# A change to a kernel

A Trainium2 kernel in raw Bass. Each change is traced through the code before it is run; then its result is given, and at the end why.

## The inputs

From the reference program:

~~~python
kernel_name = 'mk_audio_tower_d4_tok_audfeat256_r4_e63757'
~~~

The reference program's inputs, by name, type and shape:

~~~text
x: float32 [32, 256, 64]
L0_tok_w: float32 [5, 1, 64]
L0_tok_b: float32 [64]
L0_tok_gamma: float32 [64]
L0_tok_beta: float32 [64]
L0_tok_alpha: float32 [64]
L0_attn_W_alpha: float32 [64, 64]
L0_attn_W_beta: float32 [64, 64]
L0_attn_W_unary: float32 [64, 64]
L0_attn_b_unary: float32 [64]
L0_attn_W_r: float32 [64, 64]
L0_ffn_router_w: float32 [8, 64]
L0_ffn_w1: float32 [8, 64, 64]
L0_ffn_b1: float32 [8, 64]
L0_ffn_w2: float32 [8, 64, 64]
L0_ffn_b2: float32 [8, 64]
L1_attn_W: float32 [64, 64]
L1_ffn_gamma: float32 [64]
L1_ffn_beta: float32 [64]
L1_ffn_Wr: float32 [64, 8]
L1_ffn_br: float32 [8]
L1_ffn_W1: float32 [8, 64, 128]
L1_ffn_b1: float32 [8, 128]
L1_ffn_W2: float32 [8, 128, 64]
L1_ffn_b2: float32 [8, 64]
L2_attn_ln_gamma: float32 [64]
L2_attn_ln_beta: float32 [64]
L2_attn_W_qkv: float32 [768, 64]
L2_attn_W_gate: float32 [256, 64]
L2_attn_b_gate: float32 [256]
L2_attn_W_final: float32 [64, 256]
L2_attn_b_final: float32 [64]
L2_ffn_w1s: float32 [255, 64]
L2_ffn_b1s: float32 [255]
L2_ffn_w2s: float32 [255, 64, 64]
L2_ffn_b2s: float32 [255, 64]
L3_attn_Q: float32 [8, 64, 64]
L3_attn_E: float32 [8, 64, 64]
L3_ffn_Wq_pk: float32 [64, 512]
L3_ffn_pk_keys: float32 [2, 64, 8, 32]
L3_ffn_Wq: float32 [64, 512]
L3_ffn_keys_table: float32 [32768, 64]
L3_ffn_values_table: float32 [32768, 64]
L3_ffn_Wo: float32 [512, 64]
~~~

## The kernel

This version passes the check below. Parts that the changes do not touch are left out, as marked.

~~~python
from contextlib import ExitStack
import numpy as np
import concourse.bass as bass
from concourse import mybir
ALU = mybir.AluOpType
# ... lines 6 to 11 stand in the diff
GS = 4
GROUPS = SEQS // GS
TOK = GS * T
FB = F + 1
EXPERTS = 8
H2, D2 = 8, 32
NODES = 255
TREE_DEPTH = 7
PER = 8
HEADS = 8
KEYS = 64
TOPK = 16
CHUNKS = KEYS * KEYS // 128
# ... lines 25 to 30 stand in the diff
    return {
        "ident": (128, 128), "mean128": (128, 128), "off_diag": (128, 128), "upper": (128, 128),
        "causal": (128, 128),
        "tok_w": (128, TAPS * F), "tok_b": (128, F), "tok_gamma": (128, F), "tok_beta": (128, F),
        "tok_alpha": (128, F),
        "wa": (F, F), "wb": (F, F), "wu": (FB, F), "wr": (F, F),
        "m0_router": (FB, EXPERTS), "m0_w1": (FB, EXPERTS * F), "m0_w2": (128, EXPERTS * F),
# ... lines 38 to 48 left out
def lay_out(inp):
# ... lines 50 to 86 left out
    pack = np.zeros((128, sum(c for _, c in cols.values())), f)
    at = 0
    for name, (nr, nc_) in cols.items():
        assert d[name].shape == (nr, nc_), (name, d[name].shape)
        pack[:nr, at:at + nc_] = d[name]
        at += nc_
    x = np.concatenate([np.zeros((SEQS, 1, F), f), inp["x"], np.zeros((SEQS, 2, F), f)], 1)
    win = np.stack([x[:, k:k + 2 * T:2, :] for k in range(TAPS)], 2)
# ... lines 95 to 101 stand in the diff
        for p in range(2):
            head[h, p * DK:(p + 1) * DK, 64 + p * KEYS:64 + (p + 1) * KEYS] = inp["L3_ffn_pk_keys"][p, :, h, :].T
        head[h, :, 192:256] = inp["L3_ffn_Wq"][:, h * F:(h + 1) * F]
        head[h, :, 256:320] = inp["L3_ffn_Wo"][h * F:(h + 1) * F, :]
    table = np.concatenate([inp["L3_ffn_keys_table"], inp["L3_ffn_values_table"]], 1)
    table = table.reshape(HEADS, CHUNKS, 128, 2 * F).transpose(0, 2, 1, 3).reshape(HEADS, 128, CHUNKS * 2 * F)
    sel = np.zeros((2, KEYS, CHUNKS, 2, KEYS), f)
    for c in range(CHUNKS):
# ... lines 110 to 116 stand in the diff
class Memory:
    pass
def spread(ap, axis, n):
    ap = ap.unsqueeze(axis)
    shape = list(ap.shape)
    shape[axis] = n
    return ap.to_broadcast(shape)
def chain_of(eng, sem):
    count = [0]
    def link(ins):
        count[0] += 1
        ins.then_inc(sem, 1)
        eng.wait_ge(sem, count[0])
    return link
class Norm:
    def __init__(self, m, name, src, dst, turned, bank=0, eps=LN_EPS):
        self.m, self.src, self.dst, self.turned, self.bank, self.eps = m, src, dst, turned, bank, eps
        self.var, self.std = m.sem(f"{name}_var"), m.sem(f"{name}_std")
        if turned is not None:
            self.normed, self.inps, self.ready = (m.sem(f"{name}_{x}") for x in ("normed", "turned_in_psum", "turned"))
    def dve_normalize(self, v, link):
# ... lines 138 to 144 left out
        v.tensor_scalar(m.var[:], m.moments[:, :, 1], self.eps, None, ALU.add).then_inc(self.var, 1)
# ... lines 146 to 159 left out
    def act_copy(self, a):
        a.wait_ge(self.inps, 1)
        a.copy(self.turned[0:F, :], self.m.ps[0:F, self.bank, :]).then_inc(self.ready, 1)
def layer0_tokens(nc, m, g):
    loaded, parts, sums, var, std, own = (m.sem("tok_" + x) for x in (
        "window_loaded", "partial_moments", "moments_in_psum", "var", "std", "dve"))
    with nc.Block() as block:
        @block.sync
        def _(sp):
            sp.dma_start(m.window[:].rearrange("p b k -> p (b k)"), m.dram["win"][g]).then_inc(loaded, 16)
        @block.vector
        def _(v):
            link = chain_of(v, own)
            v.wait_ge(loaded, 16)
# ... lines 174 to 184 left out
            v.tensor_tensor(m.small[:, GS:2 * GS], m.small[:, GS:2 * GS], m.moments[:, :, 1], ALU.add).then_inc(parts, 1)
# ... lines 186 to 189 left out
            v.tensor_scalar(m.var[:], m.var[:], TOK_EPS, None, ALU.add).then_inc(var, 1)
# ... lines 191 to 201 left out
        def _(pe):
            pe.wait_ge(parts, 1)
            pe.matmul(m.ps[:, 0, 0:2 * GS], m.w["mean128"], m.small[:, 0:2 * GS], start=True, stop=True).then_inc(sums, 1)
        @block.scalar
        def _(a):
            a.wait_ge(var, 1)
            a.activation(m.std[:], m.var[:], ACT.Sqrt).then_inc(std, 1)
def layer0_attention(nc, m, g):
    norm = Norm(m, "l0a", m.h, m.n, m.nT)
    proj, copied, scored, masked, mixed, mixed_sb, out, own = (m.sem("l0a_" + x) for x in (
        "projected", "projections_copied", "scores", "scores_masked", "mixed", "mixed_copied", "out", "dve"))
    aT, bT = m.big[0:F, 0, :], m.big[0:F, 1, :]
    un, sT, mixT = m.big[:, 2, 0:GS * F], m.big[:, 3, :], m.big[0:F, 4, :]
    with nc.Block() as block:
        @block.tensor
        def _(pe):
# ... lines 218 to 225 left out
            for b in range(GS):
                at = slice(b * T, (b + 1) * T)
# ... lines 228 to 230 left out
            for b in range(GS):
                at = slice(b * T, (b + 1) * T)
# ... lines 233 to 239 left out
        def _(a):
            norm.act_root(a)
            norm.act_copy(a)
            a.wait_ge(proj, 1)
            a.copy(aT, m.ps[0:F, 1, :]).then_inc(copied, 1)
            a.copy(bT, m.ps[0:F, 2, :]).then_inc(copied, 1)
            a.wait_ge(mixed, 1)
            a.copy(mixT, m.ps[0:F, 5, :]).then_inc(mixed_sb, 1)
        @block.vector
        def _(v):
# ... lines 250 to 260 left out
def mixture(nc, m, which):
# ... lines 262 to 267 left out
    logits, shifted, exped, hidden, acted, out, folded, own = (m.sem(f"{name}_{x}") for x in (
# ... lines 269 to 272 left out
    with nc.Block() as block:
        @block.tensor
        def _(pe):
# ... lines 276 to 294 left out
        def _(a):
            if which:
                first.act_root(a)
            norm.act_root(a)
            norm.act_copy(a)
            a.wait_ge(shifted, 1)
            a.activation(tmp, tmp, ACT.Exp).then_inc(exped, 1)
            for u in range(units):
                a.wait_ge(hidden, u + 1)
                a.activation(act[:, u, :], m.ps[:, 2 + u % 2, :], ACT.Gelu).then_inc(acted, 1)
# ... lines 305 to 342 left out
    proj, copied, scored, maxed, exped, turned, turned_sb, out, own = (m.sem("l1a_" + x) for x in (
        "projected", "projection_copied", "scores", "max", "exp", "probs_turned", "probs_copied", "out", "dve"))
    xT, p, pT = m.big[0:F, 0, :], m.big[:, 1, :], m.big[:, 2, :]
    mx, total = m.small[:, 0:GS], m.small[:, GS:2 * GS]
    scale = F ** -0.5
# ... lines 348 to 394 left out
def layer2_attention(nc, m, g):
    norm = Norm(m, "l2a", m.h, m.n, m.nT, bank=0)
    norm2 = Norm(m, "l2a_own", m.n, m.n2, m.mT, bank=1)
    proj, copied, gated, scored, maxed, exped, vready, mixed, ogated, out, own = (m.sem("l2a_" + x) for x in (
        "projected", "projections_copied", "gate_tanh", "scores", "max", "exp", "values_scaled", "mixed", "gated",
        "out", "dve"))
    qT, kT, gT, og = m.big[:, 0:2, :], m.big[:, 2:4, :], m.big[:, 4:6, :], m.big[:, 6:8, :]
    scale = D2 ** -0.5
    pr = m.probs
    mx, total, rinv = (m.small[:, 16 * i:16 * (i + 1)] for i in range(3))
    with nc.Block() as block:
# ... lines 406 to 449 left out
        def _(a):
# ... lines 451 to 457 left out
            for pair in range(2):
                a.wait_ge(maxed, pair + 1)
                for i in range(16):
                    r, b, s = i // 4, i // 2 % 2, i % 2
                    a.activation(pr[:, pair, r, b, s, :], m.ps[:, 4 * pair + r, (i % 4) * T:(i % 4 + 1) * T], ACT.Exp,
                                 bias=m.l2max[:, pair, i:i + 1], scale=scale,
                                 accum_out=m.l2sum[:, pair, i:i + 1]).then_inc(exped, 1)
        @block.vector
        def _(v):
# ... lines 467 to 485 left out
            for pair in range(2):
                v.wait_ge(exped, 16 * (pair + 1))
                link(v.reciprocal(rinv, m.l2sum[:, pair, :]))
                for b in range(2):
                    vals = m.values[:, 2 * pair + b, :].rearrange("p (s r d) -> p s r d", s=2, r=4)
# ... lines 491 to 499 left out
def layer2_tree(nc, m, g):
    norm = Norm(m, "l2t", m.h, m.n, m.nT)
    scored, absed, acted, product, weighted, summed, own = (m.sem("l2t_" + x) for x in (
        "scores", "abs", "gelu", "products", "weighted", "summed", "dve"))
    right, ind, gate = m.tree[:, 0], m.tree[:, 1], m.tree[:, 2]
    scores = m.ps[:, 0:2, :].rearrange("p k (b n) -> p (k b) n", b=2)
    steps = [(b, c) for b in range(GS) for c in range((NODES + 1) // PER // 2)]
    with nc.Block() as block:
        @block.tensor
        def _(pe):
# ... lines 510 to 515 left out
            for i, (b, c) in enumerate(steps):
                if i >= 3:
                    pe.wait_ge(weighted, i - 2)
                for k in range(2):
                    n = min(PER, NODES - (2 * c + k) * PER) * F
                    at = (2 * c + k) * PER * F
# ... lines 522 to 525 left out
        def _(a):
            norm.act_root(a)
            norm.act_copy(a)
            a.wait_ge(scored, 1)
            a.activation(gate, scores, ACT.Abs).then_inc(absed, 1)
            a.wait_ge(absed, 1)
            a.activation(gate, gate, ACT.Gelu).then_inc(acted, 1)
        @block.vector
        def _(v):
# ... lines 535 to 546 left out
            for i, (b, c) in enumerate(steps):
# ... lines 548 to 551 left out
                v.tensor_tensor(m.weighted[:, i % 3, 0:n, :],
                                m.ps[:, 2 + 2 * (i % 3):4 + 2 * (i % 3), :].rearrange("p k (n f) -> p (k n) f", f=F)[:, 0:n, :],
                                spread(gate[:, b, 2 * c * PER:2 * c * PER + n], 2, F), ALU.mult).then_inc(weighted, 1)
# ... lines 555 to 560 left out
        def _(pool):
            for i, (b, c) in enumerate(steps):
                n = min(2 * PER, NODES - 2 * c * PER)
                pool.wait_ge(weighted, i + 1)
                if c:
                    pool.wait_ge(summed, i)
                    pool.tensor_tensor(m.summed[:, b, 0:n, :], m.summed[:, b, 0:n, :], m.weighted[:, i % 3, 0:n, :],
                                       ALU.add).then_inc(summed, 1)
                else:
                    pool.tensor_copy(m.summed[:, b], m.weighted[:, i % 3]).then_inc(summed, 1)
def layer3_attention(nc, m, g):
    norm = Norm(m, "l3a", m.h, m.n, m.nT)
    proj, copied, evals, ecopied, omega, masked, out, own = (m.sem("l3a_" + x) for x in (
        "queries", "queries_copied", "values", "values_copied", "omega", "omega_masked", "out", "dve"))
    qT = m.big
    with nc.Block() as block:
        @block.tensor
        def _(pe):
# ... lines 579 to 584 left out
            pe.wait_ge(copied, HEADS)
            for b in range(GS):
                nb = m.nT[0:F, b * T:(b + 1) * T]
                if b >= 1:
                    pe.wait_ge(ecopied, b)
                pe.matmul(m.ps[:, 3, :], nb, m.w["a3_e"], start=True, stop=True).then_inc(evals, 1)
                for half in range(2):
                    i = 2 * b + half
                    if i >= 2:
                        pe.wait_ge(masked, i - 1)
# ... lines 595 to 597 left out
                for half in range(2):
                    pe.wait_ge(masked, 2 * b + half + 1)
# ... lines 600 to 605 left out
        def _(a):
            norm.act_root(a)
            norm.act_copy(a)
            for h in range(HEADS):
                a.wait_ge(proj, h + 1)
                a.copy(qT[0:F, h, :], m.ps[0:F, 1 + h % 2, :]).then_inc(copied, 1)
            for b in range(GS):
                a.wait_ge(evals, b + 1)
                if b >= 2:
                    a.wait_ge(out, b - 1)
                a.copy(m.evals[:, b % 2, :], m.ps[:, 3, :]).then_inc(ecopied, 1)
        @block.vector
        def _(v):
            link = chain_of(v, own)
            norm.dve_normalize(v, link).then_inc(norm.normed, 1)
            for b in range(GS):
                for half in range(2):
                    v.wait_ge(omega, 2 * b + half + 1)
                    if b >= 1:
                        v.wait_ge(out, b)
                    v.tensor_tensor(m.omega[:, half, :].rearrange("p (k t) -> p k t", t=T),
                                    m.ps[:, 4 + half, :].rearrange("p (k t) -> p k t", t=T),
                                    spread(m.w["upper"], 1, 4), ALU.mult).then_inc(masked, 1)
            v.wait_ge(out, GS)
            link(v.tensor_tensor(m.h[:], m.h[:], m.ps[:, 6, 0:GS * F].rearrange("p (b f) -> p b f", b=GS), ALU.add))
def layer3_input(nc, m, g):
    norm = Norm(m, "l3i", m.h, m.n, m.nT)
    own, kept = m.sem("l3i_dve"), m.sem("l3i_kept")
    with nc.Block() as block:
        @block.tensor
        def _(pe):
            norm.pe_turn(pe)
        @block.scalar
        def _(a):
            norm.act_root(a)
            a.wait_ge(norm.inps, 1)
            a.copy(m.nT_all[:, bass.ts(g, TOK)], m.ps[0:F, 0, :]).then_inc(kept, 1)
            a.wait_ge(kept, 1)
        @block.vector
        def _(v):
            link = chain_of(v, own)
            norm.dve_normalize(v, link).then_inc(norm.normed, 1)
# ... lines 648 to 824 stand in the diff
        sems = {}
        def sem(name):
# ... lines 827 to 838 stand in the diff
        m.h_all = sb(ctx, "h_all", [128, SEQS * F])
        m.nT_all = sb(ctx, "nT_all", [F, SEQS * T])
        m.big = sb(ctx, "big", [128, 8, TOK])
        cols = pack_columns()
        m.packed = sb(ctx, "packed", [128, sum(c for _, c in cols.values())])
        m.w, at = {}, 0
        for name, (nr, n) in cols.items():
            m.w[name] = m.packed[0:nr, at:at + n]
            at += n
        with ExitStack() as phase:
# ... lines 849 to 863 left out
            m.values = sb(phase, "values", [128, GS, H2 * D2])
# ... lines 865 to 874 left out
            loaded = sem("weights_loaded")
            with nc.Block() as block:
                @block.sync
                def _(sp):
                    sp.dma_start(m.packed[:], pack).then_inc(loaded, 16)
                    sp.dma_start(m.tree_w2[:], tree_w2).then_inc(loaded, 16)
                    sp.wait_ge(loaded, 32)
                @block.vector
                def _(v):
                    v.memset(m.nT[F:FB, :], 1.0)
                    v.memset(m.mT[F:FB, :], 1.0)
                    v.memset(m.ones[:], 1.0)
            with nc.Fori(0, groups) as g:
                for layer in layers:
                    layer(nc, m, g)
                layer3_input(nc, m, g)
                nc.all_engine_barrier(sems_to_clear=used())
# ... lines 892 to 914 stand in the diff
                m.outw = sb(phase, "outw", [128, GS, F])
                loaded = sem("selectors_loaded")
                with nc.Block() as block:
                    @block.sync
# ... lines 919 to 929 stand in the diff
            def _(sp):
                n = groups * GS
                sp.dma_start(out[0:n].rearrange("b t f -> t b f"), m.h_all[:, 0:n * F].rearrange("t (b f) -> t b f", f=F)).then_inc(stored, 16)
                sp.wait_ge(stored, 16)
def kernel(**inputs):
    import concourse.bacc as bacc
# ... lines 936 to 942 stand in the diff
    return r.results[0]["out_dram"]
~~~

## The check

Each version is built for the chip and then run in the instruction-level simulator with its race detector on. The run must end, and the outputs must be finite and agree with the reference within bounds. A version can fail by a data race, a semaphore race, a deadlock, NaN or inf, wrong values, a read of memory that it has not written, or a refusal by the build. The simulator fills memory that was never written with NaN and refuses most reads of bytes that still belong to an earlier tile.

## Change 1, to the kernel above

~~~diff
--- before.py
+++ after.py
@@ -6,6 +6,7 @@
 ACT = mybir.ActivationFunctionType
 AX = mybir.AxisListType
 F32 = mybir.dt.float32
+F16 = mybir.dt.float16
 SEQS, T_IN, F = 32, 256, 64
 T = T_IN // 2
 TAPS = 5
@@ -25,6 +26,10 @@
 DK = 32
 BANKS = 8
 LOWEST = -3.0e38
+PIECE = 8
+SHIFT = 40.0
+EXP_ZERO = -87.3
+SCORE_MIN = -30000.0
 LN_EPS = 1e-5
 TOK_EPS = 1e-3
 def pack_columns():
@@ -95,7 +100,7 @@
     win = win.reshape(GROUPS, GS, T, TAPS * F).transpose(0, 2, 1, 3)
     tree_w2 = np.concatenate([inp["L2_ffn_w2s"].transpose(1, 0, 2).reshape(F, -1),
                               inp["L2_ffn_b2s"].reshape(1, -1)], 0)
-    head = np.zeros((HEADS, F, 320), f)
+    head = np.zeros((HEADS + 1, F, 320), f)
     wq_pk = inp["L3_ffn_Wq_pk"].reshape(F, 2, HEADS, DK)
     for h in range(HEADS):
         head[h, :, 0:64] = wq_pk[:, :, h, :].reshape(F, 64)
@@ -110,7 +115,7 @@
         for j in range(2):
             sel[0, :, c, j, :] = np.eye(KEYS)
             sel[1, 2 * c + j, c, j, :] = 1
-    sel = sel.reshape(128, CHUNKS * 128)
+    sel = sel.reshape(128, CHUNKS * 128).astype(np.float16)
     arrays = {"pack": pack, "win": win.reshape(GROUPS, T, GS * TAPS * F), "tree_w2": tree_w2, "head": head,
               "table": table, "sel": sel}
     return {k: np.ascontiguousarray(v) for k, v in arrays.items()}
@@ -648,177 +653,425 @@
             link(v.tensor_copy(m.h_all[:, bass.ts(g, GS * F)], m.h[:].rearrange("p b f -> p (b f)")))
 LAYERS = [layer0_tokens, layer0_attention, layer0_mixture, layer1_attention, layer1_mixture,
           layer2_attention, layer2_tree, layer3_attention]
-def load_head(nc, m, h):
-    loaded = m.sem("head_loaded")
+def stairs():
+    return [(0, 1, 16), (1, 1, 8), (2, 2, 5), (4, 4, 3), (8, 8, 1)]
+class Memory3:
+    NAMES = ("weights_loaded", "input", "query_in_psum", "query", "attn_query", "scores_in_psum", "scores", "best16",
+             "exp16", "factor", "scores_shifted", "scores_turned", "factor_spread", "high", "low", "factor_copied",
+             "sum", "exp", "weights", "product", "kv", "kv_turned", "values", "masked", "attn_max", "attn_exp",
+             "probs_turned", "probs_copied", "mixed", "mixed_copied", "out", "out_added", "dve", "output_weights")
+    def __init__(self, m, groups, heads):
+        self.m, self.groups, self.heads = m, groups, heads
+        self.s = {n: m.sem("pk_" + n) for n in self.NAMES}
+        self.links = 0
+    def pe_queries(self, pe, k):
+        m, s = self.m, self.s
+        pe.wait_ge(s["weights_loaded"], 16 * k)
+        pe.wait_ge(s["input"], k)
+        if k > 1 or m.backs:
+            pe.wait_ge(s["values"], k)
+            pe.wait_ge(s["masked"], k)
+        pe.matmul(m.ps[0:F, 6, :], m.front[:, 0:64], m.x[:], start=True, stop=True)
+        pe.matmul(m.ps[0:F, 7, :], m.front[:, 192:256], m.x[:], start=True, stop=True).then_inc(s["query_in_psum"], 1)
+    def pe_scores(self, pe, k):
+        m, s = self.m, self.s
+        pe.wait_ge(s["query"], k)
+        for b in range(GS):
+            last = pe.matmul(m.ps[:, 6, b * 128:(b + 1) * 128], m.qT[:, b * T:(b + 1) * T], m.front[:, 64:192],
+                             start=True, stop=True)
+        last.then_inc(s["scores_in_psum"], 1)
+    def pe_turn_scores(self, pe, k):
+        m, s = self.m, self.s
+        pe.wait_ge(s["scores_shifted"], k)
+        for b in range(GS):
+            at = slice(b * T, (b + 1) * T)
+            last = pe.transpose(m.ps[:, 6, at], m.sc[:, at], m.w["ident"])
+        last.then_inc(s["scores_turned"], 1)
+        pe.wait_ge(s["factor"], k)
+        if m.backs:
+            pe.wait_ge(s["out_added"], k)
+        else:
+            pe.wait_ge(s["attn_query"], k)
+        for b in range(GS):
+            at = slice(b * T, (b + 1) * T)
+            last = pe.matmul(m.ps[:, 7, at], m.factor[:, b:b + 1].to_broadcast([128, 128]), m.w["ident"],
+                             start=True, stop=True)
+        last.then_inc(s["factor_spread"], 1)
+    def pe_sum(self, pe, u, c):
+        m, s = self.m, self.s
+        n = u * CHUNKS + c
+        if n >= 4:
+            pe.wait_ge(s["weights"], n - 3)
+        if u == 1 and c == 0:
+            pe.wait_ge(s["high"], 1)
+            pe.wait_ge(s["low"], 1)
+        sel = m.sel[:, c * 128:(c + 1) * 128]
+        pe.matmul(m.ps[:, c % 4, :], sel, m.high[:, u, :], start=True, stop=False)
+        pe.matmul(m.ps[:, c % 4, :], sel, m.low[:, u, :], start=False, stop=True).then_inc(s["sum"], 1)
+    def pe_product(self, pe, u, c):
+        m, s = self.m, self.s
+        if u == 0 and c % PIECE == 0:
+            loaded = m.table_loaded[c // PIECE]
+            pe.wait_ge(loaded, 16)
+            pe.sem_clear(loaded)
+        pe.wait_ge(s["weights"], u * CHUNKS + c + 1)
+        if u == 1 and c == 0:
+            pe.wait_ge(s["kv"], 1)
+        pe.matmul(m.ps[:, 4 + u, :], m.table[:, c * 128:(c + 1) * 128], m.wts[:, (u * CHUNKS + c) % 3, :],
+                  start=c == 0, stop=c == CHUNKS - 1).then_inc(s["product"], 1)
+    def pe_attention_scores(self, pe, k, q):
+        m, s = self.m, self.s
+        pe.wait_ge(s["kv"], k)
+        if k > 1:
+            pe.wait_ge(s["high"], k - 1)
+            pe.wait_ge(s["low"], k - 1)
+            pe.wait_ge(s["factor_copied"], k - 1)
+        for b in range(GS):
+            at = slice(b * T, (b + 1) * T)
+            pe.transpose(m.ps[:, 6, at], m.kvT[:, at], m.w["ident"])
+            last = pe.matmul(m.ps[:, 7, at], m.aT[:, q, at], m.kvT[0:F, at], start=True, stop=True)
+        last.then_inc(s["kv_turned"], 1)
+    def pe_turn_probs(self, pe, k):
+        m, s = self.m, self.s
+        pe.wait_ge(s["attn_exp"], GS * k)
+        if m.fronts:
+            pe.wait_ge(s["attn_query"], k)
+        for b in range(GS):
+            at = slice(b * T, (b + 1) * T)
+            last = pe.transpose(m.ps[:, 7, at], m.probs3[:, at], m.w["ident"])
+        last.then_inc(s["probs_turned"], 1)
+    def pe_mix(self, pe, k):
+        m, s = self.m, self.s
+        pe.wait_ge(s["probs_copied"], k)
+        for b in range(GS):
+            at = slice(b * T, (b + 1) * T)
+            last = pe.matmul(m.ps[0:F, 7, at], m.vals[:, b, :], m.probsT[:, at], start=True, stop=True)
+        last.then_inc(s["mixed"], 1)
+    def pe_out(self, pe, k, q):
+        m, s = self.m, self.s
+        pe.wait_ge(s["mixed_copied"], k)
+        for b in range(GS):
+            last = pe.matmul(m.ps[:, 7, b * F:(b + 1) * F], m.mixT[:, b * T:(b + 1) * T], m.wo[:, q, :],
+                             start=True, stop=True)
+        last.then_inc(s["out"], 1)
+    def act_input(self, a, k, group):
+        m, s = self.m, self.s
+        if k > 1:
+            a.wait_ge(s["query_in_psum"], k - 1)
+        a.copy(m.x[:], m.nT_all[:, bass.ts(group, TOK)]).then_inc(s["input"], 1)
+    def act_queries(self, a, k, q):
+        m, s = self.m, self.s
+        a.wait_ge(s["query_in_psum"], k)
+        a.copy(m.qT[:], m.ps[0:F, 6, :]).then_inc(s["query"], 1)
+        a.copy(m.aT[:, q, :], m.ps[0:F, 7, :]).then_inc(s["attn_query"], 1)
+    def act_scores(self, a, k):
+        m, s = self.m, self.s
+        a.wait_ge(s["scores_in_psum"], k)
+        a.copy(m.sc[:], m.ps[:, 6, :]).then_inc(s["scores"], 1)
+    def act_exp16(self, a, k):
+        m, s = self.m, self.s
+        a.wait_ge(s["best16"], k)
+        a.activation(m.e16[:], m.v16[:], ACT.Exp)
+        a.activation(m.efloor[:], m.floor[:], ACT.Exp, bias=m.shift[:, 1:2]).then_inc(s["exp16"], 1)
+    def act_high(self, a, k, q):
+        m, s = self.m, self.s
+        a.wait_ge(s["scores_turned"], k)
+        a.copy(m.high[:, q, :], m.ps[:, 6, :]).then_inc(s["high"], 1)
+    def act_exp(self, a, u, c):
+        m, s = self.m, self.s
+        n = u * CHUNKS + c
+        a.wait_ge(s["sum"], n + 1)
+        if n >= 3:
+            a.wait_ge(s["weights"], n - 2)
+        a.activation(m.exps[:, n % 3, :], m.ps[:, c % 4, :], ACT.Exp, bias=m.shift[:, 0:1]).then_inc(s["exp"], 1)
+    def act_attention(self, a, k):
+        m, s = self.m, self.s
+        a.wait_ge(s["attn_max"], k)
+        for b in range(GS):
+            at = slice(b * T, (b + 1) * T)
+            a.activation(m.probs3[:, at], m.msk[:, at], ACT.Exp, bias=m.amax[:, b:b + 1], scale=F ** -0.5,
+                         accum_out=m.asum[:, b:b + 1]).then_inc(s["attn_exp"], 1)
+    def act_probs(self, a, k):
+        m, s = self.m, self.s
+        a.wait_ge(s["probs_turned"], k)
+        a.copy(m.probsT[:], m.ps[:, 7, :]).then_inc(s["probs_copied"], 1)
+    def act_mixed(self, a, k):
+        m, s = self.m, self.s
+        a.wait_ge(s["mixed"], k)
+        a.copy(m.mixT[:], m.ps[0:F, 7, :]).then_inc(s["mixed_copied"], 1)
+    def link(self, v, ins):
+        self.links += 1
+        ins.then_inc(self.s["dve"], 1)
+        v.wait_ge(self.s["dve"], self.links)
+    def dve_weights(self, v, u, c):
+        m, s = self.m, self.s
+        n = u * CHUNKS + c
+        v.wait_ge(s["exp"], n + 1)
+        if n >= 3:
+            v.wait_ge(s["product"], n - 2)
+        v.scalar_tensor_tensor(m.wts[:, n % 3, :], m.ps[:, c % 4, :], 0.0, m.exps[:, n % 3, :], ALU.is_ge,
+                               ALU.mult).then_inc(s["weights"], 1)
+    def scores_by_half(self):
+        return self.m.sc[:].rearrange("p (i k) -> p i k", k=KEYS)
+    def dve_first8(self, v, k, half):
+        m, s = self.m, self.s
+        v.wait_ge(s["scores"], k)
+        for i in range(half * GS, (half + 1) * GS):
+            last = v.max(m.top[:, i, 0:8], self.scores_by_half()[:, i, :])
+        self.link(v, last)
+    def dve_strike8(self, v, half):
+        m = self.m
+        for i in range(half * GS, (half + 1) * GS):
+            last = v.match_replace(out=m.rest[:, i, :], in_to_replace=m.top[:, i, 0:8],
+                                   in_values=self.scores_by_half()[:, i, :], imm_value=LOWEST)
+        self.link(v, last)
+    def dve_second8(self, v, half):
+        m = self.m
+        for i in range(half * GS, (half + 1) * GS):
+            last = v.max(m.top[:, i, 8:16], m.rest[:, i, :])
+        self.link(v, last)
+    def dve_candidates(self, v):
+        m = self.m
+        self.link(v, v.tensor_tensor(m.topd[:], m.top[:], m.top[:, :, 0:1].to_broadcast([128, 2 * GS, TOPK]), ALU.subtract))
+        pairs = m.topd[:].rearrange("p (b s) r -> p b s r", s=2)
+        at = 0
+        for a0, na, nb in stairs():
+            last = v.tensor_tensor(m.cand[:, :, at:at + na * nb].rearrange("p b (x y) -> p b x y", x=na),
+                                   spread(pairs[:, :, 0, a0:a0 + na], 3, nb), spread(pairs[:, :, 1, 0:nb], 2, na), ALU.add)
+            at += na * nb
+        self.link(v, last)
+    def dve_best16(self, v, part):
+        m = self.m
+        for b in range(GS):
+            if part == 0:
+                last = v.max(m.v16[:, b, 0:8], m.cand[:, b, :])
+            elif part == 1:
+                last = v.match_replace(out=m.cand2[:, b, :], in_to_replace=m.v16[:, b, 0:8], in_values=m.cand[:, b, :],
+                                       imm_value=LOWEST)
+            else:
+                last = v.max(m.v16[:, b, 8:16], m.cand2[:, b, :])
+        self.link(v, last)
+    def dve_floor(self, v, k):
+        m, s = self.m, self.s
+        self.link(v, v.tensor_scalar(m.floor[:], m.v16[:, :, TOPK - 1], 1.0 + 2.0 ** -19, -2.0 ** -22, ALU.mult, ALU.add))
+        v.tensor_scalar(m.floor[:], m.floor[:], EXP_ZERO, None, ALU.max).then_inc(s["best16"], 1)
+        v.wait_ge(s["best16"], k)
+    def dve_shift_scores(self, v, k):
+        m, s = self.m, self.s
+        byhalf = self.scores_by_half()
+        self.link(v, v.tensor_tensor(byhalf, byhalf, m.top[:, :, 0:1].to_broadcast([128, 2 * GS, KEYS]), ALU.subtract))
+        second = m.sc[:].rearrange("p (b s k) -> p b s k", s=2, k=KEYS)[:, :, 1, :]
+        self.link(v, v.tensor_tensor(second, second, spread(m.floor[:], 2, KEYS), ALU.subtract))
+        v.tensor_scalar(m.sc[:], m.sc[:], SCORE_MIN, None, ALU.max).then_inc(s["scores_shifted"], 1)
+    def dve_factor(self, v, k):
+        m, s = self.m, self.s
+        v.wait_ge(s["exp16"], k)
+        self.link(v, v.tensor_reduce(m.sum16[:], m.e16[:], AX.X, ALU.add))
+        self.link(v, v.reciprocal(m.sum16[:], m.sum16[:]))
+        v.tensor_tensor(m.factor[:], m.sum16[:], m.efloor[:], ALU.mult).then_inc(s["factor"], 1)
+    def dve_low(self, v, k, q):
+        m, s = self.m, self.s
+        v.wait_ge(s["high"], k)
+        v.tensor_tensor(m.low[:, q, :], m.ps[:, 6, :], m.high[:, q, :], ALU.subtract).then_inc(s["low"], 1)
+    def dve_factor_copy(self, v, k, q):
+        m, s = self.m, self.s
+        v.wait_ge(s["factor_spread"], k)
+        v.tensor_copy(m.factorT[:, q, :], m.ps[:, 7, :]).then_inc(s["factor_copied"], 1)
+    def dve_kv(self, v, k, q):
+        m, s = self.m, self.s
+        if k > 1:
+            v.wait_ge(s["product"], CHUNKS * (k - 1))
+        v.tensor_tensor(m.kvT[:], m.ps[:, 4 + q, :], m.factorT[:, q, :], ALU.mult).then_inc(s["kv"], 1)
+    def dve_values(self, v, k):
+        m, s = self.m, self.s
+        v.wait_ge(s["kv_turned"], k)
+        v.tensor_copy(m.vals[:], m.ps[:, 6, :].rearrange("p (b c) -> p b c", b=GS)[:, :, F:2 * F]).then_inc(s["values"], 1)
+        v.tensor_tensor(m.msk[:].rearrange("p (b t) -> p b t", b=GS), m.ps[:, 7, :].rearrange("p (b t) -> p b t", b=GS),
+                        spread(m.w["causal"], 1, GS), ALU.add).then_inc(s["masked"], 1)
+    def dve_attention_max(self, v, k):
+        m, s = self.m, self.s
+        v.wait_ge(s["masked"], k)
+        self.link(v, v.tensor_reduce(m.amax[:], m.msk[:].rearrange("p (b t) -> p b t", b=GS), AX.X, ALU.max))
+        v.tensor_scalar(m.amax[:], m.amax[:], -F ** -0.5, None, ALU.mult).then_inc(s["attn_max"], 1)
+    def dve_out(self, v, k, group):
+        m, s = self.m, self.s
+        v.wait_ge(s["attn_exp"], GS * k)
+        self.link(v, v.reciprocal(m.arec[:], m.asum[:]))
+        v.wait_ge(s["out"], k)
+        v.tensor_tensor(m.outw[:], m.ps[:, 7, 0:GS * F].rearrange("p (b f) -> p b f", b=GS),
+                        spread(m.arec[:], 2, F), ALU.mult).then_inc(s["out_added"], 1)
+        v.wait_ge(s["out_added"], k)
+        state = m.h_all[:, bass.ts(group, GS * F)]
+        self.link(v, v.tensor_tensor(state, state, m.outw[:].rearrange("p b f -> p (b f)"), ALU.add))
+def first_front(nc, m, lay):
+    m.fronts, m.backs = True, False
+    lay.links = 0
+    s = lay.s
     with nc.Block() as block:
         @block.sync
         def _(sp):
-            sp.dma_start(m.table[:], m.dram["table"][h]).then_inc(loaded, 16)
-            sp.dma_start(m.head[:], m.dram["head"][h]).then_inc(loaded, 16)
-            sp.wait_ge(loaded, 32)
-def stairs():
-    return [(0, 1, 16), (1, 1, 8), (2, 2, 5), (4, 4, 3), (8, 8, 1)]
-def memory_and_attention(nc, m, g):
-    names = ("input", "query_in_psum", "query", "scores_in_psum", "scores", "best", "threshold", "exp16", "limits",
-             "scores_turned", "scores_copied", "spread_in_psum", "sum", "exp", "weights", "table_product", "kv",
-             "kv_turned", "values", "attn_scores", "attn_max", "attn_exp", "probs_turned", "probs_copied", "mixed",
-             "mixed_copied", "out")
-    s = {n: m.sem("pk_" + n) for n in names}
-    own = m.sem("pk_dve")
-    wq_pk, keys, wq, wo = m.head[:, 0:64], m.head[:, 64:192], m.head[:, 192:256], m.head[:, 256:320]
-    x, qT, aT = m.big[0:F, 0, :], m.big[0:F, 1, :], m.big[0:F, 2, :]
-    sc, scT, kvT = m.big[:, 3, :], m.big[:, 4, :], m.big[:, 5, :]
-    probs, probsT, mixT = m.big[:, 6, :], m.big[:, 7, :], m.big[0:F, 3, :]
-    floor, rinv = m.floor[:, 0, :], m.floor[:, 1, :]
-    cand = m.cand
-    scb = sc.rearrange("p (b s k) -> p b s k", b=GS, s=2)
-    v16, top = m.v16, m.top
-    scale = F ** -0.5
-    with nc.Block() as block:
+            sp.dma_start(m.front[:], m.dram["head"][0, :, 0:256]).then_inc(s["weights_loaded"], 16)
+            sp.wait_ge(s["weights_loaded"], 16)
+            for i in range(CHUNKS // PIECE):
+                at = slice(i * PIECE * 128, (i + 1) * PIECE * 128)
+                sp.dma_start(m.table[:, at], m.dram["table"][0, :, at]).then_inc(m.table_loaded[i], 16)
         @block.tensor
         def _(pe):
-            pe.wait_ge(s["input"], 1)
-            pe.matmul(m.ps[0:F, 0, :], wq_pk, x, start=True, stop=True)
-            pe.matmul(m.ps[0:F, 1, :], wq, x, start=True, stop=True).then_inc(s["query_in_psum"], 1)
-            pe.wait_ge(s["query"], 2)
-            for b in range(GS):
-                last = pe.matmul(m.ps[:, 2, b * 128:(b + 1) * 128], qT[:, b * T:(b + 1) * T], keys, start=True, stop=True)
-            last.then_inc(s["scores_in_psum"], 1)
-            pe.wait_ge(s["limits"], 1)
-            for b in range(GS):
-                at = slice(b * T, (b + 1) * T)
-                last = pe.transpose(m.ps[:, 3, at], sc[:, at], m.w["ident"])
-            last.then_inc(s["scores_turned"], 1)
-            for b in range(GS):
-                at = slice(b * T, (b + 1) * T)
-                for i in range(2):
-                    last = pe.matmul(m.ps[:, i, at], m.limit[:, i, b:b + 1].to_broadcast([128, 128]), m.w["ident"],
-                                     start=True, stop=True)
-            last.then_inc(s["spread_in_psum"], 1)
-            pe.wait_ge(s["scores_copied"], 3)
-            for c in range(CHUNKS + 2):
-                if c < CHUNKS:
-                    if c >= 4:
-                        pe.wait_ge(s["weights"], c - 3)
-                    pe.matmul(m.ps[:, 4 + c % 4, :], m.sel[:, c * 128:(c + 1) * 128], scT, start=True, stop=True).then_inc(s["sum"], 1)
-                if c >= 2:
-                    k = c - 2
-                    pe.wait_ge(s["weights"], k + 1)
-                    pe.matmul(m.ps[:, 2, :], m.table[:, k * 128:(k + 1) * 128], m.wts[:, k % 3, :], start=k == 0,
-                              stop=k == CHUNKS - 1).then_inc(s["table_product"], 1)
-            pe.wait_ge(s["kv"], 1)
-            for b in range(GS):
-                at = slice(b * T, (b + 1) * T)
-                pe.transpose(m.ps[:, 0, at], kvT[:, at], m.w["ident"])
-                last = pe.matmul(m.ps[:, 1, at], aT[:, at], kvT[0:F, at], start=True, stop=True)
-            last.then_inc(s["attn_scores"], 1)
-            for b in range(GS):
-                at = slice(b * T, (b + 1) * T)
-                pe.wait_ge(s["attn_exp"], b + 1)
-                last = pe.transpose(m.ps[:, 3, at], probs[:, at], m.w["ident"])
-            last.then_inc(s["probs_turned"], 1)
-            pe.wait_ge(s["probs_copied"], 1)
-            pe.wait_ge(s["values"], 1)
-            for b in range(GS):
-                at = slice(b * T, (b + 1) * T)
-                last = pe.matmul(m.ps[0:F, 4, at], m.vals[:, b, :], probsT[:, at], start=True, stop=True)
-            last.then_inc(s["mixed"], 1)
-            pe.wait_ge(s["mixed_copied"], 1)
-            for b in range(GS):
-                last = pe.matmul(m.ps[:, 5, b * F:(b + 1) * F], mixT[:, b * T:(b + 1) * T], wo, start=True, stop=True)
-            last.then_inc(s["out"], 1)
+            lay.pe_queries(pe, 1)
+            lay.pe_scores(pe, 1)
+            lay.pe_turn_scores(pe, 1)
         @block.scalar
         def _(a):
-            a.copy(x, m.nT_all[:, bass.ts(g, TOK)]).then_inc(s["input"], 1)
-            a.wait_ge(s["query_in_psum"], 1)
-            a.copy(qT, m.ps[0:F, 0, :]).then_inc(s["query"], 1)
-            a.copy(aT, m.ps[0:F, 1, :]).then_inc(s["query"], 1)
-            a.wait_ge(s["scores_in_psum"], 1)
-            a.copy(sc, m.ps[:, 2, :]).then_inc(s["scores"], 1)
-            a.wait_ge(s["threshold"], 1)
-            a.activation(m.e16[:], m.d16[:], ACT.Exp).then_inc(s["exp16"], 1)
-            a.wait_ge(s["scores_turned"], 1)
-            a.copy(scT, m.ps[:, 3, :]).then_inc(s["scores_copied"], 1)
-            for c in range(CHUNKS):
-                a.wait_ge(s["sum"], c + 1)
-                if c >= 3:
-                    a.wait_ge(s["weights"], c - 2)
-                a.activation(m.exps[:, c % 3, :], m.ps[:, 4 + c % 4, :], ACT.Exp).then_inc(s["exp"], 1)
-            a.wait_ge(s["attn_max"], 1)
-            for b in range(GS):
-                at = slice(b * T, (b + 1) * T)
-                a.activation(probs[:, at], m.msk[:, at], ACT.Exp, bias=m.amax[:, b:b + 1], scale=scale,
-                             accum_out=m.asum[:, b:b + 1]).then_inc(s["attn_exp"], 1)
-            a.wait_ge(s["probs_turned"], 1)
-            a.copy(probsT, m.ps[:, 3, :]).then_inc(s["probs_copied"], 1)
-            a.wait_ge(s["mixed"], 1)
-            a.copy(mixT, m.ps[0:F, 4, :]).then_inc(s["mixed_copied"], 1)
+            lay.act_input(a, 1, 0)
+            lay.act_queries(a, 1, 0)
+            lay.act_scores(a, 1)
+            lay.act_exp16(a, 1)
+            lay.act_high(a, 1, 0)
         @block.vector
         def _(v):
-            link = chain_of(v, own)
-            v.wait_ge(s["scores"], 1)
-            for i in range(2 * GS):
-                last = v.max(top[:, i, 0:8], scb[:, i // 2, i % 2, :])
-            link(last)
-            for i in range(2 * GS):
-                last = v.match_replace(out=m.rest[:, i, :], in_to_replace=top[:, i, 0:8], in_values=scb[:, i // 2, i % 2, :],
-                                       imm_value=LOWEST)
-            link(last)
-            for i in range(2 * GS):
-                last = v.max(top[:, i, 8:16], m.rest[:, i, :])
-            link(last)
-            at = 0
-            for a0, na, nb in stairs():
-                for b in range(GS):
-                    last = v.tensor_tensor(cand[:, b, at:at + na * nb].rearrange("p (x y) -> p x y", x=na),
-                                           spread(top[:, 2 * b, a0:a0 + na], 2, nb),
-                                           spread(top[:, 2 * b + 1, 0:nb], 1, na), ALU.add)
-                at += na * nb
-            link(last)
-            for b in range(GS):
-                last = v.max(v16[:, b, 0:8], cand[:, b, :])
-            link(last)
-            for b in range(GS):
-                last = v.match_replace(out=m.cand2[:, b, :], in_to_replace=v16[:, b, 0:8], in_values=cand[:, b, :],
-                                       imm_value=LOWEST)
-            link(last)
-            for b in range(GS):
-                last = v.max(v16[:, b, 8:16], m.cand2[:, b, :])
-            link(last)
-            v.tensor_tensor(m.d16[:], v16[:], v16[:, :, 0:1].to_broadcast([128, GS, TOPK]), ALU.subtract).then_inc(s["threshold"], 1)
-            v.wait_ge(s["threshold"], 1)
-            link(v.tensor_tensor(scb[:, :, 1, :], scb[:, :, 1, :], v16[:, :, 0:1].to_broadcast([128, GS, KEYS]), ALU.subtract))
-            link(v.scalar_tensor_tensor(m.mag[:], top[:, :, 0], -1.0, top[:, :, 0], ALU.mult, ALU.max))
-            link(v.tensor_reduce(m.mag2[:], m.mag[:].rearrange("p (b s) -> p b s", s=2), AX.X, ALU.add))
-            link(v.scalar_tensor_tensor(m.limit[:, 0, :], m.mag2[:], -2.0 ** -20, m.d16[:, :, TOPK - 1], ALU.mult, ALU.add))
-            v.wait_ge(s["exp16"], 1)
-            link(v.tensor_reduce(m.mag2[:], m.e16[:], AX.X, ALU.add))
-            v.reciprocal(m.limit[:, 1, :], m.mag2[:]).then_inc(s["limits"], 1)
-            v.wait_ge(s["spread_in_psum"], 1)
-            v.tensor_copy(floor, m.ps[:, 0, :]).then_inc(s["scores_copied"], 1)
-            v.tensor_copy(rinv, m.ps[:, 1, :]).then_inc(s["scores_copied"], 1)
-            v.wait_ge(s["scores_copied"], 3)
-            for c in range(CHUNKS):
-                v.wait_ge(s["exp"], c + 1)
-                if c >= 3:
-                    v.wait_ge(s["table_product"], c - 2)
-                link(v.tensor_tensor(m.wts[:, c % 3, :], m.ps[:, 4 + c % 4, :], floor, ALU.is_ge))
-                v.tensor_tensor(m.wts[:, c % 3, :], m.wts[:, c % 3, :], m.exps[:, c % 3, :], ALU.mult).then_inc(s["weights"], 1)
-            v.wait_ge(s["table_product"], CHUNKS)
-            v.tensor_tensor(kvT, m.ps[:, 2, :], rinv, ALU.mult).then_inc(s["kv"], 1)
-            v.wait_ge(s["attn_scores"], 1)
-            v.tensor_copy(m.vals[:], m.ps[:, 0, :].rearrange("p (b c) -> p b c", b=GS)[:, :, F:2 * F]).then_inc(s["values"], 1)
-            link(v.tensor_tensor(m.msk[:].rearrange("p (b t) -> p b t", b=GS), m.ps[:, 1, :].rearrange("p (b t) -> p b t", b=GS),
-                                 spread(m.w["causal"], 1, GS), ALU.add))
-            link(v.tensor_reduce(m.amax[:], m.msk[:].rearrange("p (b t) -> p b t", b=GS), AX.X, ALU.max))
-            v.tensor_scalar(m.amax[:], m.amax[:], -scale, None, ALU.mult).then_inc(s["attn_max"], 1)
-            v.wait_ge(s["attn_exp"], GS)
-            link(v.reciprocal(m.arec[:], m.asum[:]))
-            v.wait_ge(s["out"], 1)
-            link(v.tensor_tensor(m.outw[:], m.ps[:, 5, 0:GS * F].rearrange("p (b f) -> p b f", b=GS),
-                                 spread(m.arec[:], 2, F), ALU.mult))
-            state = m.h_all[:, bass.ts(g, GS * F)]
-            link(v.tensor_tensor(state, state, m.outw[:].rearrange("p b f -> p (b f)"), ALU.add))
+            v.memset(m.ps[:, 5, :], 0.0)
+            v.memset(m.factorT[:, 1, :], 0.0)
+            v.memset(m.aT[:, 1, :], 0.0)
+            v.memset(m.wo[:, 1, :], 0.0)
+            for half in range(2):
+                lay.dve_first8(v, 1, half)
+                lay.dve_strike8(v, half)
+                lay.dve_second8(v, half)
+            lay.dve_candidates(v)
+            for part in range(3):
+                lay.dve_best16(v, part)
+            lay.dve_floor(v, 1)
+            lay.dve_shift_scores(v, 1)
+            lay.dve_factor(v, 1)
+            lay.dve_low(v, 1, 0)
+            lay.dve_factor_copy(v, 1, 0)
+def two_units(nc, m, lay, j):
+    m.fronts, m.backs = True, True
+    lay.links = 0
+    s = lay.s
+    groups, heads = lay.groups, lay.heads
+    with nc.Block() as block:
+        @block.sync
+        def _(sp):
+            for u in range(2):
+                k = u + 1
+                if k > 1:
+                    sp.wait_ge(s["scores_in_psum"], k - 1)
+                sp.dma_start(m.front[:], m.dram["head"][(j * 2 + (u + 1)) // groups, :, 0:256]).then_inc(s["weights_loaded"], 16)
+                sp.dma_start(m.wo[:, u, :], m.dram["head"][(j * 2 + u) // groups, :, 256:320]).then_inc(s["output_weights"], 16)
+            for i in range(CHUNKS // PIECE):
+                at = slice(i * PIECE * 128, (i + 1) * PIECE * 128)
+                sp.wait_ge(s["product"], CHUNKS + (i + 1) * PIECE)
+                sp.dma_start(m.table[:, at], m.dram["table"][(j * 2 + 2) // groups % heads, :, at]).then_inc(m.table_loaded[i], 16)
+        @block.tensor
+        def _(pe):
+            for u in range(2):
+                k = u + 1
+                for c in range(CHUNKS):
+                    lay.pe_sum(pe, u, c)
+                    if c >= 2:
+                        lay.pe_product(pe, u, c - 2)
+                    elif u == 1:
+                        lay.pe_product(pe, 0, CHUNKS - 2 + c)
+                    if c == 4:
+                        lay.pe_attention_scores(pe, k, 1 - u)
+                    if c == 7:
+                        lay.pe_queries(pe, k)
+                    if c == 10:
+                        lay.pe_scores(pe, k)
+                    if c == 12:
+                        lay.pe_turn_probs(pe, k)
+                    if c == 15:
+                        lay.pe_mix(pe, k)
+                    if c == 18:
+                        lay.pe_out(pe, k, 1 - u)
+                    if c == 27:
+                        lay.pe_turn_scores(pe, k)
+            for c in range(CHUNKS - 2, CHUNKS):
+                lay.pe_product(pe, 1, c)
+            pe.wait_ge(s["output_weights"], 32)
+        @block.scalar
+        def _(a):
+            for u in range(2):
+                k = u + 1
+                for c in range(CHUNKS):
+                    lay.act_exp(a, u, c)
+                    if c == 0:
+                        lay.act_input(a, k, (j * 2 + (u + 1)) % groups)
+                    if c == 8:
+                        lay.act_queries(a, k, 1 - u)
+                    if c == 9:
+                        lay.act_attention(a, k)
+                    if c == 11:
+                        lay.act_scores(a, k)
+                    if c == 13:
+                        lay.act_probs(a, k)
+                    if c == 16:
+                        lay.act_mixed(a, k)
+                    if c == 24:
+                        lay.act_exp16(a, k)
+                    if c == 28:
+                        lay.act_high(a, k, 1 - u)
+        @block.vector
+        def _(v):
+            for u in range(2):
+                k = u + 1
+                for c in range(CHUNKS):
+                    lay.dve_weights(v, u, c)
+                    if c == 2:
+                        lay.dve_kv(v, k, 1 - u)
+                    if c == 5:
+                        lay.dve_values(v, k)
+                    if c == 6:
+                        lay.dve_attention_max(v, k)
+                    if c in (12, 13):
+                        lay.dve_first8(v, k, c - 12)
+                    if c in (14, 15):
+                        lay.dve_strike8(v, c - 14)
+                    if c in (16, 17):
+                        lay.dve_second8(v, c - 16)
+                    if c == 18:
+                        lay.dve_candidates(v)
+                    if c == 19:
+                        lay.dve_out(v, k, (j * 2 + (u + groups - 1)) % groups)
+                    if c in (20, 21, 22):
+                        lay.dve_best16(v, c - 20)
+                    if c == 23:
+                        lay.dve_floor(v, k)
+                    if c == 24:
+                        lay.dve_shift_scores(v, k)
+                    if c == 25:
+                        lay.dve_factor(v, k)
+                    if c == 29:
+                        lay.dve_low(v, k, 1 - u)
+                    if c == 30:
+                        lay.dve_factor_copy(v, k, 1 - u)
+def last_back(nc, m, lay):
+    m.fronts, m.backs = False, True
+    lay.links = 0
+    with nc.Block() as block:
+        @block.sync
+        def _(sp):
+            for loaded in m.table_loaded:
+                sp.wait_ge(loaded, 16)
+        @block.tensor
+        def _(pe):
+            lay.pe_attention_scores(pe, 1, 1)
+            lay.pe_turn_probs(pe, 1)
+            pe.wait_ge(lay.s["values"], 1)
+            lay.pe_mix(pe, 1)
+            lay.pe_out(pe, 1, 1)
+        @block.scalar
+        def _(a):
+            lay.act_attention(a, 1)
+            lay.act_probs(a, 1)
+            lay.act_mixed(a, 1)
+        @block.vector
+        def _(v):
+            lay.dve_kv(v, 1, 1)
+            lay.dve_values(v, 1)
+            lay.dve_attention_max(v, 1)
+            lay.dve_out(v, 1, lay.groups - 1)
 def audio_tower(nc, win, pack, tree_w2, head, table, sel, out, layers=LAYERS, last=True, groups=GROUPS, heads=HEADS):
     with ExitStack() as ctx:
         m = Memory()
@@ -827,12 +1080,13 @@
             if name not in sems:
                 sems[name] = ctx.enter_context(nc.semaphore(name))
             return sems[name]
-        def sb(where, name, shape):
-            return where.enter_context(nc.sbuf_tensor(name, shape, F32))
+        def sb(where, name, shape, dtype=F32):
+            return where.enter_context(nc.sbuf_tensor(name, shape, dtype))
         def used():
             nums = [x.num for x in sems.values()]
             assert max(nums) - min(nums) + 1 == len(nums)
             return range(min(nums), max(nums) + 1)
+        m.table_loaded = [ctx.enter_context(nc.semaphore(f"table_piece_{i}_loaded")) for i in range(CHUNKS // PIECE)]
         m.sem = sem
         m.dram = {"win": win, "table": table, "head": head}
         m.ps = ctx.enter_context(nc.psum_tensor("ps", [128, BANKS, 512], F32))
@@ -892,23 +1146,36 @@
         if last:
             with ExitStack() as phase:
                 m.table = sb(phase, "table", [128, CHUNKS * 2 * F])
-                m.head = sb(phase, "head", [F, 320])
-                m.sel = sb(phase, "sel", [128, CHUNKS * 128])
+                m.front = sb(phase, "front", [F, 256])
+                m.wo = sb(phase, "wo", [F, 2, F])
+                m.sel = sb(phase, "sel", [128, CHUNKS * 128], F16)
+                m.x = sb(phase, "x", [F, TOK])
+                m.qT = sb(phase, "qT", [F, TOK])
+                m.aT = sb(phase, "aT", [F, 2, TOK])
+                m.sc = sb(phase, "sc", [128, TOK])
                 m.top = sb(phase, "top", [128, 2 * GS, TOPK])
+                m.topd = sb(phase, "topd", [128, 2 * GS, TOPK])
                 m.rest = sb(phase, "rest", [128, 2 * GS, KEYS])
                 m.cand = sb(phase, "cand", [128, GS, 54])
                 m.cand2 = sb(phase, "cand2", [128, GS, 54])
                 m.v16 = sb(phase, "v16", [128, GS, TOPK])
-                m.d16 = sb(phase, "d16", [128, GS, TOPK])
                 m.e16 = sb(phase, "e16", [128, GS, TOPK])
-                m.mag = sb(phase, "mag", [128, 2 * GS])
-                m.mag2 = sb(phase, "mag2", [128, GS])
-                m.limit = sb(phase, "limit", [128, 2, GS])
-                m.floor = sb(phase, "floor", [128, 2, TOK])
+                m.floor = sb(phase, "floor", [128, GS])
+                m.efloor = sb(phase, "efloor", [128, GS])
+                m.sum16 = sb(phase, "sum16", [128, GS])
+                m.factor = sb(phase, "factor", [128, GS])
+                m.factorT = sb(phase, "factorT", [128, 2, TOK])
+                m.high = sb(phase, "high", [128, 2, TOK], F16)
+                m.low = sb(phase, "low", [128, 2, TOK], F16)
+                m.shift = sb(phase, "shift", [128, 2])
                 m.exps = sb(phase, "exps", [128, 3, TOK])
                 m.wts = sb(phase, "wts", [128, 3, TOK])
+                m.kvT = sb(phase, "kvT", [128, TOK])
                 m.vals = sb(phase, "vals", [128, GS, F])
                 m.msk = sb(phase, "msk", [128, TOK])
+                m.probs3 = sb(phase, "probs3", [128, TOK])
+                m.probsT = sb(phase, "probsT", [128, TOK])
+                m.mixT = sb(phase, "mixT", [F, TOK])
                 m.amax = sb(phase, "amax", [128, GS])
                 m.asum = sb(phase, "asum", [128, GS])
                 m.arec = sb(phase, "arec", [128, GS])
@@ -919,11 +1186,17 @@
                     def _(sp):
                         sp.dma_start(m.sel[:], sel).then_inc(loaded, 16)
                         sp.wait_ge(loaded, 16)
-                with nc.Fori(0, heads) as h:
-                    load_head(nc, m, h)
-                    with nc.Fori(0, groups) as g:
-                        memory_and_attention(nc, m, g)
-                        nc.all_engine_barrier(sems_to_clear=used())
+                    @block.vector
+                    def _(v):
+                        v.memset(m.shift[:, 0:1], -SHIFT)
+                        v.memset(m.shift[:, 1:2], SHIFT)
+                lay = Memory3(m, groups, heads)
+                first_front(nc, m, lay)
+                nc.all_engine_barrier(sems_to_clear=used())
+                with nc.Fori(0, heads * groups // 2) as j:
+                    two_units(nc, m, lay, j)
+                    nc.all_engine_barrier(sems_to_clear=used())
+                last_back(nc, m, lay)
         stored = sem("stored")
         with nc.Block() as block:
             @block.sync
@@ -936,7 +1209,7 @@
     from concourse.bass_utils import run_bass_kernel_spmd
     arrays = lay_out({k: np.asarray(v) for k, v in inputs.items()})
     nc = bacc.Bacc("TRN2", target_bir_lowering=False, num_devices=1)
-    args = {k: nc.dram_tensor(k + "_dram", a.shape, F32, kind="ExternalInput").ap() for k, a in arrays.items()}
+    args = {k: nc.dram_tensor(k + "_dram", a.shape, mybir.dt.from_np(a.dtype), kind="ExternalInput").ap() for k, a in arrays.items()}
     out = nc.dram_tensor("out_dram", (SEQS, T, F), F32, kind="ExternalOutput").ap()
     audio_tower(nc, **args, out=out)
     r = run_bass_kernel_spmd(nc, [{k + "_dram": a for k, a in arrays.items()}], core_ids=[0])
~~~

### Trace

1. The hunks in order:
- Constants: `F16`, `PIECE`, `SHIFT`, `EXP_ZERO` and `SCORE_MIN`.
- `lay_out`: `head` gets nine rows, and `sel` becomes float16.
- `load_head` and `memory_and_attention` are removed. `Memory3` methods run from `first_front`, `two_units` and `last_back`, over banks 0 to 3 (sums), 4 and 5 (products), 6 and 7 (the rest), and about 34 semaphores.
- `sb` takes a dtype, and four `table_loaded` semaphores stand outside `sems`.
- Buffers: `front`, two-slot `wo`, `aT`, `high`, `low` and `factorT`, and others.
- The driver: one `Fori` over 32 pairs of units.
- DRAM dtypes are taken from the arrays.

2. Index bounds. `(j * 2 + (u + 1)) // groups` at j=31, u=1 gives 64 // 8 = 8, and `HEADS + 1` rows cover it. The table index `(j * 2 + 2) // groups % heads` gives 8 % 8 = 0. The output group at j=0, u=0 is 7, and it adds a zero, because `first_front` sets bank 5, `factorT[:, 1]`, `aT[:, 1]` and `wo[:, 1]` to 0.0. Those four memsets are the first writers of the previous-unit slots.

3. Does the table refill collide with its readers or with the clear? In u=0, `pe_product` waits `loaded` at 16 and clears it for c = 0, 8, 16, 24. The refill waits `product >= CHUNKS + (i + 1) * PIECE`: 40, 48, 56, 64. Product 40 comes after the last u=1 read of piece 0, and after the clear on the same queue. The next wait lies beyond the barrier, and `last_back` waits for all four. This closes for both the bytes and the semaphores.

4. Rotation of sums, exponentials and weights. At n=4 the PE waits `weights` 1 before it rewrites bank 0. At n=3 ACT waits `weights` 1 before `exps` slot 0, and DVE waits `product` 1 before `wts` slot 0. At n=32 the bank is 0 and the PE waits `weights` 29, which is n=28, the last user of bank 0. Products of chunks 30 and 31 of unit 0 are issued at c=0 and 1 of unit 1. `dve_kv` at u=1 waits `product` 32, which covers them. No cycle results: those products need weights 31 and 32, which DVE issues earlier.

5. Banks 6 and 7. `pe_attention_scores` at c=4 writes both. `pe_queries` at c=7 waits `values` and `masked`. `pe_scores` at c=10 waits `query` for bank 6. `pe_turn_probs` waits `attn_query` for bank 7. Mixing follows `probs_copied`, and output follows `mixed_copied`. The factor spread waits `out_added`. For k=2 the next entry waits `high`, `low` and `factor_copied` at 1. Every handover of these two banks is covered.

6. Operand legality. `sel`, `high` and `low` are all float16 on the PE, with fp32 output in PSUM. The float16 writes go to SBUF. Each DVE instruction in question has at most one tensor input from PSUM: `dve_low` takes bank 6 and `high`, and `dve_weights` takes one bank and `exps`. Nothing here breaks a stated rule. Whether the builder accepts `//` and `%` on the loop variable is not shown by the printed lines.

7. The front weights. At u=1 the SP waits `sp.wait_ge(s["scores_in_psum"], k - 1)`, that is 1, before it overwrites `m.front`. The last readers of the old front are `pe_queries` at c=7 and `pe_scores` at c=10, and `scores_in_psum` is raised by the latter's last matmul. The Trainium skill's TensorE page states that matmuls start and complete in program order, so this closes for `front`.

8. The output weights ride on that same wait. The next SP line is `sp.dma_start(m.wo[:, u, :], ...)`, with u=1 writing slot 1. Who still reads slot 1 in this block? `lay.pe_out(pe, k, 1 - u)` runs at c=18 of u=0, with q=1, and its matmuls take `m.wo[:, q, :]` as the moving operand. The SP is released at c=10 of that unit. Between c=10 and c=18 the PE still has to issue the turned probabilities, the mix and eight chunks. Does anything hold the DMA until those reads end? Its only wait is `scores_in_psum` 1. Does anything hold the PE until the DMA lands? `output_weights` is waited once, `pe.wait_ge(s["output_weights"], 32)`, at the end of the PE body. `weights_loaded` at 32 is waited only in `pe_queries` of k=2, after the read, and counts another transfer. The write to slot 1 and the read of slot 1 are therefore unordered, and j=0 already has the pair.

9. Does slot 0 have the mirror fault? At u=0 the SP starts the DMA into `m.wo[:, 0, :]`, raising `output_weights` by 16. At u=1, c=18, `pe_out(pe, 2, 0)` reads slot 0. `pe_out` waits only `mixed_copied`. The indirect path is `weights_loaded` 32 in `pe_queries` of k=2, raised by two `front` transfers; the second is issued after `wo` slot 0, but the Trainium skill's DMA page states that completion is not FIFO per issuing engine, so its semaphore says nothing about the earlier transfer. The read at u=1 therefore has no edge from the write either, although in time it would usually be long finished.

10. Would equal bytes hide step 8? Slot 1 holds unit 2j-1 and is rewritten for unit 2j+1. Within one head these are the same weights. At j=0 the old content is zeros and the new is head 0, and `kvT` is zero there, so values may still agree. At a head boundary the values would differ. The access pair is unordered in any case, which a race detector judges without regard to the values.

11. Remaining places. `x` is rewritten for k=2 after `query_in_psum` 1. `kvT` is rewritten after `kv_turned`, through `dve_values`. `high[:, 1 - u]` is rewritten after the sums of the other unit. `asum` is read by DVE before the next `attn_max` lets ACT rewrite it. `efloor` and `e16` share one increment on ACT's in-order queue. These hold.

12. Weighing. The banks, the rotation and the table pieces close. The `wo` slots do not: slot 1 is overwritten under a wait that protects only `front`, and slot 0 is read with no completion wait. The slot 1 pair is unordered in the first trip of the loop, ahead of any value comparison. The forecast is a data race in SBUF on `m.wo` between the SP's DMA and the PE's `pe_out`; a build refusal over the index arithmetic is the smaller remaining risk.

Verdict before the run: it fails with a data race (chance of passing: 5 in 100).

### Result

The version failed with a data race.

~~~text
RaceCondition: Single-core race (core 0)
READ(wo) without proper synchronization with prior op WRITE(wo) that updates pk_output_weights to 32, but this READ only waited on pk_output_weights >= 0. The prior op is SDMA packets on HWDGE queue of SP (qSPDynamicHW) engines 0,1,2,3,4,5,6,7,8,9,10,11,12,13,14,15 (#19 on engine 0).
Prior Instruction I-2075 :  SP DMACopy out=[dt.float32@wo_set+64:[[128, 64], [1, 64]], R64[SP_bcreg0_lo:SP_bcreg0_hi]] in=[dt.float32@head_dram_set:R[SP_tmp_2073][[320, 64], [1, 64]], R64[SP_bcreg0_lo:SP_bcreg0_hi]] queue=qSPDynamicHW mode=Copy oob_is_err=True cce_op=AluOpType.bypass single_packet=False ant_dge_precooked=False  update:S[pk_output_weights]+=16
Current Instruction I-2229 :  PE Matmult wait:S[pk_mixed_copied]>=1 out=[dt.float32@ps_set+3584:[[4096, 128], [1, 64]]] in=[dt.float32@wo_set+64:[[128, 64], [1, 64]], dt.float32@mixT_set:[[512, 64], [1, 128]]] start_tensor_calc=True stop_tensor_calc=True tile_size=(64, 128) tile_position=(0, 0) 
~~~

## Trying a fix

Step 8 found it: I-2075 is the DMA into `wo` slot 1, and I-2229 is the k=1 `pe_out` matmul, with 0 counted of `pk_output_weights`. The DMA needs a wait on `out` 1; step 9's slot 0 read needs a landing wait.

~~~diff
--- before.py
+++ after.py
@@ -959,4 +959,6 @@
                     sp.wait_ge(s["scores_in_psum"], k - 1)
                 sp.dma_start(m.front[:], m.dram["head"][(j * 2 + (u + 1)) // groups, :, 0:256]).then_inc(s["weights_loaded"], 16)
+                if k > 1:
+                    sp.wait_ge(s["out"], k - 1)
                 sp.dma_start(m.wo[:, u, :], m.dram["head"][(j * 2 + u) // groups, :, 256:320]).then_inc(s["output_weights"], 16)
             for i in range(CHUNKS // PIECE):
@@ -985,4 +987,5 @@
                         lay.pe_mix(pe, k)
                     if c == 18:
+                        pe.wait_ge(s["output_weights"], 16 * k)
                         lay.pe_out(pe, k, 1 - u)
                     if c == 27:
~~~

`out` 1 places the slot 1 DMA after its readers. The PE counts 16 before it raises `out` 1, so the second DMA's increments are ordered after that wait, and slot 0 has landed before its read. The wait for 32 needs only `out` 1, so no cycle arises; `last_back` gets no new wait. The remaining risk is a later race or the accuracy of the float16 split, both hidden so far. Chance of passing: 84 in 100.

The patched version passed the check.

The run confirms that the two waits together pass; the patched version was not run on a chip. `sp.wait_ge(s["out"], k - 1)` cures the slot 1 fault and gives up the load's overlap with c == 10 to c == 18. "step 9's slot 0 read needs a landing wait" is false: `weights_loaded` 32 covers it. The wait at `16 * k` is more order than needed: at k=2 it holds slot 0's read for slot 1's load.

## Why change 1 failed

A refill of a buffer must be ordered after the last read of its old contents, and a wait for a signal raised before that read does not serve; the rule comes from the message and the code. Before the change, `load_head` filled one `head` buffer in a block of its own and waited `loaded` at 32, and each group ended in `nc.all_engine_barrier`, so no load overlapped a reader.

A chip has the same unordered accesses; at a head boundary slot 1 could hold the next head's weights early and give wrong numbers (not run).

The trace in hindsight. The trace's forecast was right, and step 8 decided it. Step 9 is false, and step 12 repeats it where it says that slot 0 is read with no completion wait. The DMA page's warning concerns a later transfer that runs on fewer engines than the earlier one; the same page says that an engine's semaphore increment lands only after that engine's earlier writes. The second `front` transfer and the `wo` transfer both have 64 partitions, so both run on all 16 engines. `weights_loaded` 32, awaited in `pe_queries` at c == 7 of unit 1, therefore covers the earlier write of slot 0. The patched version waits for slot 0 explicitly, so its run does not test this point. The result settles step 6's doubt: the build accepted the index arithmetic. Steps 4 and 5 agree with the patched version's clean run in the simulator.

To carry over. When a prefetch of two buffers shares one wait, check that wait against the last reader of each buffer separately; here `scores_in_psum` freed `front` but not the slot of `wo` read later by `pe_out`.
